# A change to a kernel

A Trainium2 kernel in raw Bass. Each change is traced through the code before it is run; then its result is given, and at the end why.

## The inputs

From the reference program:

~~~python
kernel_name = 'mk_xattn_seq_d2_seqx_r4_f62b4f'
~~~

The reference program's inputs, by name, type and shape:

~~~text
x: float32 [8, 256, 512]
ctx_2048: float32 [8, 256, 512]
mask_1x1xSxS2_fc1: float32 [1, 1, 256, 256]
mask_Bx1xSxS2_ff1: float32 [8, 1, 256, 256]
L0_xattn_ln1_s: float32 [512]
L0_xattn_ln1_b: float32 [512]
L0_xattn_w_qkv: float32 [512, 1536]
L0_xattn_b_qkv: float32 [1536]
L0_xattn_w_ao: float32 [512, 512]
L0_xattn_b_ao: float32 [512]
L0_xattn_ln2_s: float32 [512]
L0_xattn_ln2_b: float32 [512]
L0_xattn_w_q: float32 [512, 512]
L0_xattn_b_q: float32 [512]
L0_xattn_w_kv: float32 [512, 1024]
L0_xattn_b_kv: float32 [1024]
L0_xattn_w_co: float32 [512, 512]
L0_xattn_b_co: float32 [512]
L0_xattn_ln3_s: float32 [512]
L0_xattn_ln3_b: float32 [512]
L0_xattn_w1: float32 [512, 2048]
L0_xattn_b1: float32 [2048]
L0_xattn_w2: float32 [2048, 512]
L0_xattn_b2: float32 [512]
L1_xattn_ln1_w: float32 [512]
L1_xattn_ln1_b: float32 [512]
L1_xattn_ln2_w: float32 [512]
L1_xattn_ln2_b: float32 [512]
L1_xattn_maa_x: float32 [512]
L1_xattn_maa_w1: float32 [512, 160]
L1_xattn_maa_w2: float32 [5, 32, 512]
L1_xattn_maa_stack: float32 [1, 5, 512]
L1_xattn_time_decay: float32 [512]
L1_xattn_td_w1: float32 [512, 64]
L1_xattn_td_w2: float32 [64, 512]
L1_xattn_u: float32 [32, 16, 1]
L1_xattn_Wr: float32 [512, 512]
L1_xattn_Wk: float32 [512, 512]
L1_xattn_Wv: float32 [512, 512]
L1_xattn_Wg: float32 [512, 512]
L1_xattn_Wo: float32 [512, 512]
L1_xattn_gn_w: float32 [512]
L1_xattn_gn_b: float32 [512]
L1_xattn_ffn_maa_k: float32 [512]
L1_xattn_ffn_maa_r: float32 [512]
L1_xattn_Wfk: float32 [512, 512]
L1_xattn_Wfr: float32 [512, 512]
L1_xattn_Wfv: float32 [512, 512]
~~~

## The kernel

This version passes the check below. Parts that the changes do not touch are left out, as marked.

~~~python
from contextlib import ExitStack
import concourse.bass as bass
from concourse import mybir
F32 = mybir.dt.float32
ALU = mybir.AluOpType
ACT = mybir.ActivationFunctionType
AX_X = mybir.AxisListType.X
P = 128
BATCH, SEQ, DM = 8, 256, 512
TT = SEQ // P
CG = DM // P
NH, HD = 16, 32
# ... lines 13 to 21 left out
MIX = 5
MIX_RANK = 32
DECAY_RANK = 64
# ... lines 25 to 28 left out
V_PARTS = 4
V_ROWS = HS // V_PARTS
class Tally:
    def __init__(self, sem, per, unit=1, by=None):
        self.sem, self.per, self.unit, self.by = sem, per, unit, by
# ... lines 34 to 41 left out
def attention_block(nc, sems, T, keep, x2_dram, x3_dram):
    with ExitStack() as ctx:
        def sb(name, *shape):
            return ctx.enter_context(nc.sbuf_tensor("a_" + name, list(shape), F32))
        def sem(name):
            return sems.enter_context(nc.semaphore("a_" + name))
# ... lines 48 to 81 left out
        S = psum("S", HPG, TT * SEQ)
# ... lines 83 to 111 left out
        weights_in = sem("weights_in")
# ... lines 113 to 194 left out
        N_WEIGHT_DMAS, N_BIAS_DMAS = 4, 2
# ... lines 196 to 207 left out
        def _(sp):
# ... lines 209 to 307 left out
            for name, tile in (("w_ao", w_ao), ("w_q", w_q), ("w_kv", w_kv), ("w_co", w_co)):
                sp.dma_start(tile[:, :, :], T[name].rearrange("(c p) n -> p c n", p=P)).then_inc(weights_in, 16)
# ... lines 310 to 392 left out
        def _(pe):
            pe.wait_ge(consts_made, 2)
            class Filler:
# ... lines 396 to 410 left out
                def turn(self, name, k, src):
                    bank, full = self.claim(name, k)
                    for c in range(2):
                        for a in range(TT):
                            col = (2 * (k % 2) + c) * P
                            last = nc.tensor.transpose(bank[:, c * SEQ + a * P:c * SEQ + (a + 1) * P],
                                                       src[:, a * DM + col:a * DM + col + P], ident[:, :])
                    last.then_inc(full, 1)
                def project_T(self, name, k, w, col, actT, reads=None):
                    bank, full = self.claim(name, k, reads)
# ... lines 421 to 425 left out
                    last.then_inc(full, 1)
                def project(self, name, a, w, col, actT, reads=None):
                    bank, full = self.claim(name, a, reads)
# ... lines 429 to 431 left out
                    last.then_inc(full, 1)
# ... lines 433 to 472 left out
                def ff1(self, i):
                    w1 = self.ff_weights(1, i // 2)
                    bank, full = self.claim("f1", i, ("hT3", 1, 0) if i == 0 else None)
                    for m in range(2):
                        col = (2 * (i % 2) + m) * P
# ... lines 478 to 480 left out
                    last.then_inc(full, 1)
                def ff2(self, i):
# ... lines 483 to 486 left out
                    bank, full = self.claim(name, k, ("f1", 2 * quarter + 1, earlier) if a == 0 else None)
# ... lines 488 to 490 left out
                    last.then_inc(full, 1)
            def scores(quad, masked=None):
# ... lines 493 to 498 left out
                for a in range(TT):
                    for j in range(HPG):
                        rows = slice(j * HD, (j + 1) * HD)
                        last = nc.tensor.matmul(S[:, j, a * SEQ:(a + 1) * SEQ], qT[rows, at, g, a * P:(a + 1) * P],
                                                kT[rows, at, g, :], start=True, stop=True)
# ... lines 504 to 531 left out
            def iteration(t):
# ... lines 533 to 589 left out
                if self_ and not cross:
                    pe.wait_ge(weights_in, 16 * N_WEIGHT_DMAS)
# ... lines 592 to 659 left out
        def _(dve):
# ... lines 661 to 668 left out
            def ln_apply(d, st, src):
# ... lines 670 to 672 left out
                for a in range(TT):
                    last = nc.vector.tensor_scalar(h[:, a * DM:(a + 1) * DM], src[:, a * DM:(a + 1) * DM],
                                                   meanvar[:, a, 0:1], rstd[:, a:a + 1], ALU.subtract, ALU.mult)
                last.then_inc(h_made[st].sem, 1)
            def take_q(d, name, at, bias, k):
                dve.wait_ge(*g_filled(d, name, k))
                for m in range(2):
                    last = nc.vector.tensor_scalar(qT[:, at, 2 * k + m, :], g_bank(name, k)[:, m * SEQ:(m + 1) * SEQ],
                                                   vec[:, vi[bias], 2 * k + m:2 * k + m + 1], None, ALU.add)
# ... lines 682 to 686 left out
            def take_self_out(d, k, xc_read):
# ... lines 688 to 692 left out
                nc.vector.tensor_tensor(x[:, k * DM:(k + 1) * DM], g_bank("ao", k)[:, :],
                                        xb[:, k * DM:(k + 1) * DM], ALU.add).then_inc(g_taken["self", "dve"].sem, 1)
                dve.wait_ge(*g_emptied(d, "ao", k))
                ln_half("self", x, k)
            def take_cross_out(d, k):
# ... lines 698 to 701 left out
                nc.vector.tensor_tensor(xo[:, k * DM:(k + 1) * DM], g_bank("co", k)[:, :],
                                        xc[:, k * DM:(k + 1) * DM], ALU.add).then_inc(g_taken["out", "dve"].sem, 1)
            def take_context(quad):
                at, g, d = quad
                dve.wait_ge(o_full[at].sem, o_full[at].at(d, g + 1))
                nc.vector.tensor_scalar(ctxT[:, at, g, :], O[:, 0:SEQ], vec[:, vi["b_v2" if at else "b_v1"], g:g + 1],
                                        None, ALU.add).then_inc(o_taken[at].sem, 1)
            def mask_scores(quad):
                at, g, d = quad
                dve.wait_ge(s_full[at].sem, s_full[at].at(d, g + 1))
                for pair in range(2):
                    last = nc.vector.scalar_tensor_tensor(out=score[:, 2 * pair:2 * pair + 2, :], in0=S[:, 2 * pair:2 * pair + 2, :],
                                                          scalar=-SCORE_SCALE,
                                                          in1=mask[:, at:at + 1, :].to_broadcast([P, 2, TT * SEQ]),
                                                          op0=ALU.mult, op1=ALU.mult)
                last.then_inc(s_taken[at].sem, 1)
            def find_lows(quad):
# ... lines 719 to 721 left out
                for j in range(HPG):
                    for a in range(TT):
                        sc = score[:, j, a * SEQ:(a + 1) * SEQ]
                        last = nc.vector.tensor_tensor_reduce(sc, sc, fill[:, at, a * SEQ:(a + 1) * SEQ], 1.0, 3.0e38,
                                                              ALU.add, ALU.min, low[:, HPG * g + j, a:a + 1])
# ... lines 727 to 733 left out
            def take_ff2(i):
# ... lines 735 to 742 left out
                nc.vector.tensor_tensor(y, g_bank(name, k)[:, :], y, ALU.add)\
                    .then_inc(g_taken[G_TILES[place[name][k]][0], "dve"].sem, 1)
            def fill_mask(at):
                return nc.vector.tensor_scalar(fill[:, at, :], mask[:, at, :], -MASKED, MASKED, ALU.mult, ALU.add)
# ... lines 747 to 880 left out
        def _(act):
# ... lines 882 to 887 left out
            def take_T(d, name, k, dst, scale, bias):
                act.wait_ge(*g_filled(d, name, k))
                bank = g_bank(name, k)
                if scale is None and bias is None:
                    last = nc.scalar.activation(dst[:, 2 * k:2 * k + 2, :].rearrange("p c t -> p (c t)"),
                                                bank[:, :], ACT.Copy)
                else:
                    for m in range(2):
                        c = 2 * k + m
                        last = nc.scalar.activation(dst[:, c, :], bank[:, m * SEQ:(m + 1) * SEQ], ACT.Identity,
# ... lines 898 to 1020 left out
def vectors_b(T):
    for f in range(MIX):
        T[f"stack{f}"] = T["maa_stack"][0, f, :]
    T["u_flat"] = T["u"].rearrange("h s a -> (h s a)")
    T["vecs_b"] = ["m_ln1_w", "m_ln1_b", "m_ln2_w", "m_ln2_b", "maa_x", "time_decay", "u_flat", "gn_w", "gn_b",
                   "ffn_maa_k", "ffn_maa_r", "ln3_s", "ln3_b"] + [f"stack{f}" for f in range(MIX)]
def recurrent_block(nc, sems, T, keep, x2_dram, x3_dram, out_dram):
    with ExitStack() as ctx:
        def sb(name, *shape):
            return ctx.enter_context(nc.sbuf_tensor("b_" + name, list(shape), F32))
        def sem(name):
            return sems.enter_context(nc.semaphore("b_" + name))
# ... lines 1033 to 1040 left out
        W |= {n: shared[i] for n, i in SHARED.items()}
        w_early = keep["w_early"]
        w_ring = [w_early[:, :, i * DM:(i + 1) * DM] for i in range(2)]
# ... lines 1044 to 1052 stand in the diff
                              "u_head", "same_quad", "state_rows", "stateT"))
        x2, xf = (keep[n][:, :].rearrange("p (a n) -> p a n", a=TT) for n in ("x_early", "enc_early"))
        hTf = keep["hT_early"]
        xa = sb("xa", P, TT, DM)
        xaT = sb("xaT", P, CG, SEQ + 1)
# ... lines 1058 to 1065 stand in the diff
        meanvar = sb("meanvar", P, 3, TT, 2)
        std = sb("std", P, 3, TT)
        rstd = sb("rstd", P, 3, TT)
# ... lines 1069 to 1086 left out
        TILES = {
            "a": [("xaT", "act")] * 2 + [("t1", "act")] + [("mix0", "dve"), ("mix1", "dve")] * 2
            + [("k", "act")] * 2 + [("td1", "act")] + [("mix2", "dve"), ("mix3", "dve")] * 2 + [("td2", "act")] * 2
            + [("v", "act")] * 2 + [("r", "act")] * 2 + [("mix4", "dve")] * 2
# ... lines 1091 to 1094 left out
        where, full, taken = {}, {}, {}
        for part_name, tiles in TILES.items():
# ... lines 1097 to 1100 left out
            full[part_name] = Tally(sem(f"{part_name}_full"), sum(t is not None for t in tiles), by="pe")
# ... lines 1102 to 1116 left out
        def tile(name, k):
            if name in place:
                return BANKS["f"][place[name][k] % 2]
            which, n = where[name][k]
            return BANKS[which][n % len(BANKS[which])]
        def upto(which, n, who):
            return sum(t is not None and who in (None, t[1]) for t in TILES[which][:n + 1])
        def filled(b, name, k):
# ... lines 1125 to 1129 left out
            return full[which].sem, full[which].at(b, upto(which, n, None))
# ... lines 1131 to 1145 left out
        def full_sem(name):
            if name in place:
                return f_full[F_TILES[place[name][0]][0]].sem
            return full[where[name][0][0]].sem
        def empty_sem(name):
            if name in place:
                st, _, who = F_TILES[place[name][0]]
                return f_taken[st, who].sem
            which, n = where[name][0]
            return taken[which][TILES[which][n][1]].sem
# ... lines 1156 to 1173 left out
            def f_emptied(self, back, m):
                st, name, _ = F_TILES[m]
                return emptied(self.base - STAGES.index(st) - back, name, place[name].index(m))
# ... lines 1177 to 1183 stand in the diff
        ring_in = [Tally(sem(f"ring_in{i}"), len(FF_STEPS) // 2, 16) for i in range(2)]
        shared_in = {n: Tally(sem("in_" + n), 1, 16) for n in SHARED}
# ... lines 1186 to 1196 left out
        mix_made = Tally(sem("mix_made"), MIX)
# ... lines 1198 to 1237 left out
        def col(name, c):
            return vec[:, vi[name], c:c + 1]
# ... lines 1240 to 1248 left out
        def scan_rows(s):
            return o_dram[s, :, :].rearrange("(h u j) (e t) -> j e h u t", h=N_HEADS, j=JCOLS, e=2)
# ... lines 1251 to 1258 stand in the diff
                rows = v_dram[s, :, :].rearrange("(h q j) t -> h q (j t)", q=V_PARTS, j=V_ROWS)[:, part:part + 1, :]
                sp.dma_start(vs[:, part % 2, :, :].rearrange("p j t -> p (j t)"),
                             rows.to_broadcast([N_HEADS, IQ, V_ROWS * SEQ])).then_inc(vs_in[part].sem, 16)
# ... lines 1262 to 1283 left out
            def body(t):
# ... lines 1285 to 1387 left out
                if a is not None:
                    put(a, "g", 1, g_dram, gT[:, :, :], g_out)
                    put(a, "bonus", 1, bv_dram, mixed[:, 0, :, :], bv_out)
# ... lines 1391 to 1402 left out
                    sp.dma_start(x3_dram[f, :, :].rearrange("(a p) n -> p a n", p=P), xf[:, :, :])\
                        .then_inc(x3_out.sem, 16)
            x2_in.done(sp, 2)
# ... lines 1406 to 1423 stand in the diff
            for tally in (bv_out, g_out, o_out, out_out):
                tally.prime(sp)
            pipeline(sp, body)
# ... lines 1427 to 1433 stand in the diff
                pool.wait_ge(*emptied(a, f"mix{f}", 1))
                alone(pool)
                nc.gpsimd.tensor_tensor(mixed[:, f % 2, :, :], mixed[:, f % 2, :, :], xaT[:, :, 1:SEQ + 1], ALU.add)\
                    .then_inc(mix_made.sem, 1)
            def body(t):
                l, f, a, s, d = t.stages()
                if f is not None:
# ... lines 1441 to 1447 left out
                    nc.gpsimd.tensor_tensor(xf[:, :, :], x2[:, :, :], b2_all[:, :, :].to_broadcast([P, TT, DM]), ALU.add)\
                        .then_inc(xf_made.sem, 1)
                if a is not None:
                    pool.wait_ge(*emptied(a, "xaT", 1))
                    alone(pool)
                    nc.gpsimd.tensor_tensor(sx[:, :, :], xaT[:, :, 0:SEQ], xaT[:, :, 1:SEQ + 1], ALU.subtract)\
# ... lines 1454 to 1458 left out
                if s is not None and s != LAST:
# ... lines 1460 to 1462 left out
                    nc.gpsimd.tensor_tensor(o[:, :, :], o[:, :, :], bv[:, :, :], ALU.add).then_inc(o_made.sem, 1)
                if a is not None and f is not None:
                    add_xa(a, 4)
                if s is not None and s != LAST:
                    pool.wait_ge(rstd_made.sem, rstd_made.at(s, 1))
                    alone(pool)
                    nc.gpsimd.tensor_tensor(o[:, :, :], o[:, :, :], sq[:, :, :], ALU.mult).then_inc(y_made.sem, 1)
# ... lines 1470 to 1475 left out
        def _(pe):
# ... lines 1477 to 1496 left out
            def ff1(t, f, i):
# ... lines 1498 to 1500 left out
                bank = claim(t, "f1", i)
                for m in range(2):
                    col_ = (2 * (i % 2) + m) * P
                    for cg in range(CG):
                        last = nc.tensor.matmul(bank[:, m * SEQ:(m + 1) * SEQ], w1[:, cg, col_:col_ + P], hTf[:, cg, :],
                                                start=(cg == 0), stop=(cg == CG - 1))
                last.then_inc(full_sem("f1"), 1)
            def ff2(t, f, i):
                quarter, at = i // 2, i % 2
                w2 = ff_weights(f, 2, quarter)
                bank = claim(t, "f2", i, place["f1"][2 * quarter + 1] if at == 0 else None)
                for cg in range(CG):
                    last = nc.tensor.matmul(bank[:, :], f1T(quarter, cg)[:, at * P:(at + 1) * P], w2[:, cg, :],
                                            start=(cg == 0), stop=(cg == CG - 1))
                last.then_inc(full_sem("f2"), 1)
            def turn(b, name, src, t=None):
                for k in range(2):
# ... lines 1518 to 1526 left out
                    last.then_inc(full_sem(name), 1)
            def project_T(b, name, w, act, tiles=range(2)):
                for k in tiles:
# ... lines 1530 to 1535 left out
                    last.then_inc(full_sem(name), 1)
            def project(b, name, w, act):
                for a in range(TT):
# ... lines 1539 to 1542 left out
                    last.then_inc(full_sem(name), 1)
            def by_group(b, name, weight_of, act_of):
                for k in range(2):
                    pe.wait_ge(*bank_free(b, name, k))
                    for m in range(2):
                        last = nc.tensor.matmul(tile(name, k)[:, m * SEQ:(m + 1) * SEQ], weight_of(2 * k + m),
                                                act_of(2 * k + m), start=True, stop=True)
                    last.then_inc(full_sem(name), 1)
            def mix_pair(a, fs, k):
                if fs[0] == 0 and k == 0:
                    pe.wait_ge(*emptied(a, "t1", 0))
                for f in fs:
                    pe.wait_ge(*bank_free(a, f"mix{f}", k))
                for m in range(2):
                    c = 2 * k + m
# ... lines 1558 to 1576 stand in the diff
                if u % (STEPS // 2) == 0:
                    pe.wait_ge(osum_made.sem, osum_made.at(s, u // (STEPS // 2)))
                for i in range(IROWS):
                    for j in range(JCOLS):
                        for e in range(2):
                            m = 2 * j + e
                            last = nc.tensor.matmul(bank[m * N_HEADS:(m + 1) * N_HEADS, at:at + SEQ // 2],
# ... lines 1584 to 1587 left out
            def group_norm_last(s):
# ... lines 1589 to 1603 left out
                for a in range(TT):
                    output(sx, a, range(CG), True, False)
                pe.wait_ge(o_in.sem, o_in.at(s, 1))
                for k in range(2):
                    deviation(o, k, False).then_inc(full_sem("dev"), 1)
                pe.wait_ge(*emptied(s, "bonus", 1))
                for k in range(2):
# ... lines 1611 to 1614 left out
                    last.then_inc(full_sem("var"), 1)
                for k in range(2):
                    pe.wait_ge(yg_made.sem, yg_made.at(s, k + 1))
                    for a in range(TT):
                        last = output(o, a, (2 * k, 2 * k + 1), False, True)
                        if k == 1:
                            last.then_inc(full_sem("wo"), 1)
            def first_weights():
                pe.wait_ge(weights_made, 1)
                pe.wait_ge(weights_in, 16 * N_WEIGHT_DMAS)
# ... lines 1625 to 1627 left out
            def body(t):
# ... lines 1629 to 1644 left out
                    pe.wait_ge(xr_made.sem, xr_made.at(d, 2))
                    project(d, "rr", W["Wfr"], g)
                if a is not None:
# ... lines 1648 to 1659 stand in the diff
                    mix_pair(a, (0, 1), 0)
                if d is not None:
                    pe.wait_ge(kk_made.sem, kk_made.at(d, 1))
# ... lines 1663 to 1671 left out
                if a is not None:
                    first_weights()
                    pe.wait_ge(mix_made.sem, mix_made.at(a, 1))
# ... lines 1675 to 1684 stand in the diff
                if s is not None:
                    add_rows(s, 5)
                if f is not None:
# ... lines 1688 to 1692 left out
                if a is not None:
                    pe.wait_ge(*emptied(a, "td1", 0))
                    by_halves(a, "td2", DECAY_RANK, lambda rows, cg: td_w2[rows, cg * P:(cg + 1) * P],
                              lambda rows: tdt[rows, :])
# ... lines 1697 to 1700 left out
                if a is not None:
                    pe.wait_ge(mix_made.sem, mix_made.at(a, 3))
                    project_T(a, "v", loaded("Wv", a), mixed[:, 0, :, :])
# ... lines 1704 to 1706 left out
                    add_rows(s, 7)
                if a is not None:
# ... lines 1709 to 1715 stand in the diff
                    ff1(t, f, 5)
                def gate(tiles):
                    pe.wait_ge(mix_made.sem, mix_made.at(a, 5))
                    project_T(a, "g", loaded("Wg", a), mixed[:, 0, :, :], tiles)
# ... lines 1720 to 1731 left out
                if a is not None:
# ... lines 1733 to 1735 left out
                    by_group(a, "bonus", lambda cg: u_head[:, cg, :], lambda cg: mixed[:, 1, cg, :])
# ... lines 1737 to 1759 left out
            for tally in full.values():
# ... lines 1761 to 1763 left out
        def _(dve):
# ... lines 1765 to 1768 left out
            for cg in range(CG):
                last = nc.vector.tensor_scalar(u_head[:, cg, :], same_head[:, :], col("u_flat", cg), None, ALU.mult)
# ... lines 1771 to 1775 left out
            def step(s, u):
# ... lines 1777 to 1783 left out
                nc.vector.tensor_tensor(slot[:, :, :, 1:SEQ + 1],
                                        ks[:, :, :].unsqueeze(1).to_broadcast([P, JCOLS, IROWS, SEQ]),
                                        vs[:, u // 2 % 2, u % 2 * JCOLS:(u % 2 + 1) * JCOLS, :].unsqueeze(2)
                                        .to_broadcast([P, JCOLS, IROWS, SEQ]), ALU.mult).then_inc(kv_made.sem, 1)
# ... lines 1788 to 1792 left out
                for j in range(JCOLS):
                    x_ = flat(slot[:, j, :, :])
                    last = nc.vector.tensor_tensor_scan(x_, flat(ws[:, :, :]), x_, 0.0, ALU.mult, ALU.add)
# ... lines 1796 to 1800 left out
                nc.vector.tensor_tensor(x_, x_, rs[:, :, :].unsqueeze(1).to_broadcast([P, JCOLS, IROWS, SEQ]),
                                        ALU.mult).then_inc(weighed.sem, 1)
            def shift(a, f, k):
                dve.wait_ge(*filled(a, f"mix{f}", k))
                if f == 0 and k == 0:
                    dve.wait_ge(bv_out.sem, bv_out.at(a, 0))
                for m in range(2):
                    c = 2 * k + m
                    last = nc.vector.scalar_tensor_tensor(out=mixed[:, f % 2, c, :],
                                                          in0=tile(f"mix{f}", k)[:, m * SEQ:(m + 1) * SEQ],
                                                          scalar=col(f"stack{f}", c), in1=sx[:, c, :],
                                                          op0=ALU.add, op1=ALU.mult)
                last.then_inc(empty_sem(f"mix{f}"), 1)
# ... lines 1814 to 1824 left out
            def ln_apply(b, i, src, dst, links, std_made, h_made):
# ... lines 1826 to 1828 left out
                for a in range(TT):
                    last = nc.vector.tensor_scalar(dst[:, a, :], src[:, a, :], meanvar[:, i, a, 0:1], rstd[:, i, a:a + 1],
                                                   ALU.subtract, ALU.mult)
                last.then_inc(h_made.sem, 1)
            def finish_last(s):
                dve.wait_ge(yn_made.sem, yn_made.at(s, 2))
                for k in range(2):
                    dve.wait_ge(*emptied(s, "dev", k))
                    nc.vector.tensor_tensor(flat(o[:, 2 * k:2 * k + 2, :]), tile("dev", k)[:, :],
                                            flat(g[:, 2 * k:2 * k + 2, :]), ALU.mult).then_inc(y_made.sem, 1)
                for k in range(2):
# ... lines 1840 to 1842 left out
                    nc.vector.tensor_tensor(x_, x_, flat(sq[:, 2 * k:2 * k + 2, :]), ALU.mult).then_inc(yg_made.sem, 1)
                dve.wait_ge(xr_in.sem, xr_in.at(s, 1))
                for k in range(TT):
                    dve.wait_ge(*filled(s, "wo", k))
                    nc.vector.tensor_tensor(xr[:, k, :], tail_tile("wo", k)[:, :], xr[:, k, :], ALU.add)\
                        .then_inc(empty_sem("wo"), 1)
# ... lines 1849 to 1856 left out
                for k in range(2):
                    dve.wait_ge(*emptied(s, "xcT", k))
                    two = slice(2 * k, 2 * k + 2)
# ... lines 1860 to 1862 left out
                    for cg in (2 * k, 2 * k + 1):
                        last = nc.vector.scalar_tensor_tensor(out=bv[:, cg, :], in0=sx2[:, cg, :],
                                                              scalar=col("ffn_maa_k", cg), in1=xcT[:, cg, 1:SEQ + 1],
                                                              op0=ALU.mult, op1=ALU.add)
                last.then_inc(xr_made.sem, 1)
                for cg in range(CG):
                    last = nc.vector.scalar_tensor_tensor(out=g[:, cg, :], in0=sx2[:, cg, :],
                                                          scalar=col("ffn_maa_r", cg), in1=xcT[:, cg, 1:SEQ + 1],
                                                          op0=ALU.mult, op1=ALU.add)
                last.then_inc(xr_made.sem, 1)
            def take_ff2(f, i):
# ... lines 1874 to 1879 left out
                nc.vector.tensor_tensor(xf[:, at, :], tile("f2", i)[:, :], xf[:, at, :], ALU.add)\
                    .then_inc(empty_sem("f2"), 1)
            def body(t):
# ... lines 1883 to 1891 left out
                if a is not None:
                    dve.wait_ge(sx_made.sem, sx_made.at(a, 1))
                    for cg in range(CG):
                        last = nc.vector.scalar_tensor_tensor(out=z[:, cg, :], in0=sx[:, cg, :],
                                                              scalar=col("maa_x", cg), in1=xaT[:, cg, 1:SEQ + 1],
                                                              op0=ALU.mult, op1=ALU.add)
# ... lines 1898 to 1904 left out
                if d is not None:
                    dve.wait_ge(*emptied(d, "rr", 1))
                    for k in range(TT):
                        dve.wait_ge(*filled(d, "kv", k))
                        x_ = flat(o[:, 2 * k:2 * k + 2, :])
                        nc.vector.scalar_tensor_tensor(out=x_, in0=x_, scalar=1.0, in1=tile("kv", k)[:, :],
                                                       op0=ALU.add, op1=ALU.mult).then_inc(empty_sem("kv"), 1)
                        if d == LAST:
                            dve.wait_ge(*emptied(d, "kv", k))
                            nc.vector.scalar_tensor_tensor(out=xr[:, k, :], in0=x_, scalar=0.5, in1=xr[:, k, :],
                                                           op0=ALU.mult, op1=ALU.add).then_inc(out_made.sem, 1)
                if a is not None:
                    shift_pair(a, (0, 1), 1)
                if d is not None and d != LAST:
                    dve.wait_ge(*emptied(d, "kv", 1))
                    x_ = xr[:, :, :].rearrange("p a n -> p (a n)")
                    nc.vector.scalar_tensor_tensor(out=x_, in0=flat(o[:, :, :]), scalar=0.5, in1=x_, op0=ALU.mult,
                                                   op1=ALU.add).then_inc(out_made.sem, 1)
# ... lines 1923 to 1945 left out
                if a is not None:
# ... lines 1947 to 1949 left out
                    nc.vector.tensor_tensor(mixed[:, 1, :, :], kT[:, :, :], rT[:, :, :], ALU.mult).then_inc(rk_made.sem, 1)
                    step(a, 0)
                    for k in range(2):
                        dve.wait_ge(tanh_g.sem, tanh_g.at(a, k + 1))
                        x_ = flat(gT[:, 2 * k:2 * k + 2, :])
                        nc.vector.scalar_tensor_tensor(out=x_, in0=x_, scalar=1.0, in1=tile("g", k)[:, :],
                                                       op0=ALU.add, op1=ALU.mult).then_inc(empty_sem("g"), 1)
                    for k in range(2):
                        dve.wait_ge(*filled(a, "bonus", k))
                        nc.vector.tensor_tensor(flat(mixed[:, 0, 2 * k:2 * k + 2, :]), tile("bonus", k)[:, :],
                                                flat(vT[:, 2 * k:2 * k + 2, :]), ALU.mult)\
                            .then_inc(empty_sem("bonus"), 1)
# ... lines 1962 to 1964 left out
                if s is not None:
# ... lines 1966 to 1968 left out
                    nc.vector.scalar_tensor_tensor(out=flat(o[:, :, :]), in0=flat(o[:, :, :]), scalar=0.5,
                                                   in1=flat(g[:, :, :]), op0=ALU.mult, op1=ALU.mult)\
# ... lines 1971 to 1975 left out
                if s is not None:
                    for k in range(TT):
                        dve.wait_ge(*filled(s, "wo", k))
                        nc.vector.tensor_tensor(xr[:, k, :], tile("wo", k)[:, :], xr[:, k, :], ALU.add)\
                            .then_inc(empty_sem("wo"), 1)
# ... lines 1981 to 1990 left out
                if s is not None:
                    dve.wait_ge(sx2_made.sem, sx2_made.at(s, 1))
                    for dst, name in ((bv, "ffn_maa_k"), (g, "ffn_maa_r")):
                        for cg in range(CG):
                            last = nc.vector.scalar_tensor_tensor(out=dst[:, cg, :], in0=sx2[:, cg, :],
                                                                  scalar=col(name, cg), in1=xcT[:, cg, 1:SEQ + 1],
                                                                  op0=ALU.mult, op1=ALU.add)
# ... lines 1998 to 2005 left out
        def _(act):
# ... lines 2007 to 2014 left out
            def take_ln(b, name, dst, scale, bias, which):
                nc.scalar.copy(dst[:, :, 0:1], stateT[:, :, bass.ds(2 * b + which, 1)])
                for k in range(2):
                    act.wait_ge(*filled(b, name, k))
                    for m in range(2):
                        cg = 2 * k + m
                        last = nc.scalar.activation(dst[:, cg, 1:SEQ + 1], tile(name, k)[:, m * SEQ:(m + 1) * SEQ],
                                                    ACT.Identity, bias=col(bias, cg), scale=col(scale, cg))
                    last.then_inc(empty_sem(name), 1)
            def take(a, name, dst, dram_):
                for k in range(2):
# ... lines 2026 to 2028 left out
                    nc.scalar.activation(flat(dst[:, 2 * k:2 * k + 2, :]), tile(name, k)[:, :], ACT.Copy).then_inc(empty_sem(name), 1)
# ... lines 2030 to 2040 left out
            def take_rows(s, half):
                act.wait_ge(y_summed.sem, y_summed.at(s, (half + 1) * STEPS // 2))
                if half == 0:
                    act.wait_ge(o_out.sem, o_out.at(s, 0))
                nc.scalar.activation(flat(osum[:, STEPS // 2 * half:STEPS // 2 * (half + 1), :]), YS[:, :], ACT.Copy)\
# ... lines 2046 to 2052 left out
            def store_half(s, half, tiles):
                act.wait_ge(osum_made.sem, osum_made.at(s, half + 1))
                alone(act)
                us = slice(STEPS // 2 * half, STEPS // 2 * (half + 1))
# ... lines 2057 to 2059 left out
            def gates_last(s):
# ... lines 2061 to 2063 left out
                for dst, name in ((sx, "gn_b"), (g, "gn_w")):
                    for cg in range(CG):
                        last = nc.scalar.activation(dst[:, cg, :], z[:, cg, :], ACT.Copy, scale=col(name, cg))
                last.then_inc(yn_made.sem, 1)
            def group_norm_last(s):
                nc.scalar.activation(std[:, 0, :], eps_col[:, :].to_broadcast([P, TT]), ACT.Ln)
                for k in range(2):
                    act.wait_ge(*filled(s, "dev", k))
                    nc.scalar.activation(flat(sq[:, 2 * k:2 * k + 2, :]), tile("dev", k)[:, :], ACT.Square)\
                        .then_inc(empty_sem("dev"), 1)
                for k in range(2):
                    act.wait_ge(*filled(s, "var", k))
                    nc.scalar.activation(flat(sq[:, 2 * k:2 * k + 2, :]), tail_tile("var", k)[:, :], ACT.Ln,
                                         bias=eps_col[:, :]).then_inc(empty_sem("var"), 1)
# ... lines 2078 to 2081 left out
            def gelu(f, i):
# ... lines 2083 to 2087 left out
                last.then_inc(empty_sem("f1"), 1)
            def take_hidden(l):
                for k in range(2):
                    act.wait_ge(*filled(l, "hT3", k))
                    for m in range(2):
                        cg = 2 * k + m
                        last = nc.scalar.activation(hTf[:, cg, :], tile("hT3", k)[:, m * SEQ:(m + 1) * SEQ],
                                                    ACT.Identity, bias=col("ln3_b", cg), scale=col("ln3_s", cg))
                    last.then_inc(empty_sem("hT3"), 1)
            def body(t):
# ... lines 2098 to 2104 left out
                if d is not None:
                    for k in range(2):
                        act.wait_ge(*filled(d, "kk", k))
                        nc.scalar.activation(flat(sq[:, 2 * k:2 * k + 2, :]), tile("kk", k)[:, :], ACT.Relu)\
                            .then_inc(empty_sem("kk"), 1)
# ... lines 2110 to 2117 left out
                if d is not None:
                    for k in range(TT):
                        act.wait_ge(*filled(d, "rr", k))
                        nc.scalar.activation(flat(o[:, 2 * k:2 * k + 2, :]), tile("rr", k)[:, :], ACT.Tanh, scale=0.5)\
# ... lines 2122 to 2128 stand in the diff
                    take_rows(s, 0)
                    if s == LAST:
                        store_half(s, 0, range(JMOD))
# ... lines 2132 to 2134 left out
                    begin(s, 6)
                if f is not None and d is not None:
                    gelu(f, 2)
# ... lines 2138 to 2144 stand in the diff
                    begin(s, 7)
                if a is not None:
                    for k in range(2):
                        act.wait_ge(*filled(a, "td2", k))
                        if k == 0:
                            act.wait_ge(kwvr_out["w"].sem, kwvr_out["w"].at(a, 0))
                        for m in range(2):
                            cg = 2 * k + m
                            last = nc.scalar.activation(wT[:, cg, 1:SEQ + 1], tile("td2", k)[:, m * SEQ:(m + 1) * SEQ],
                                                        ACT.Exp, bias=col("time_decay", cg))
                        last.then_inc(empty_sem("td2"), 1)
                    act.wait_ge(*emptied(a, "td2", 1))
                    nc.scalar.activation(wT[:, :, 1:SEQ + 1], wT[:, :, 1:SEQ + 1], ACT.Exp, scale=-1.0)\
                        .then_inc(w_made.sem, 1)
                    act.wait_ge(w_made.sem, w_made.at(a, 1))
                    alone(act)
                    act.dma_start(w_dram[a, :, :].rearrange("(c p) t -> p c t", p=P), wT[:, :, :])\
# ... lines 2162 to 2185 left out
                if s is not None and s != LAST:
# ... lines 2187 to 2190 left out
                    for k in range(2):
                        nc.scalar.activation(flat(o[:, 2 * k:2 * k + 2, :]), tile("dev", k)[:, :], ACT.Copy)\
                            .then_inc(empty_sem("dev"), 1)
                    act.wait_ge(*filled(s, "var", 1))
                    for k in range(2):
                        nc.scalar.activation(flat(sq[:, 2 * k:2 * k + 2, :]), tile("var", k)[:, :], ACT.Ln,
                                             bias=eps_col[:, :]).then_inc(empty_sem("var"), 1)
                    act.wait_ge(*emptied(s, "var", 1))
                    nc.scalar.activation(sq[:, :, :], sq[:, :, :], ACT.Exp, scale=-0.5).then_inc(rstd_made.sem, 1)
                if a is not None:
                    for k in range(2):
# ... lines 2202 to 2204 left out
                        nc.scalar.activation(flat(gT[:, 2 * k:2 * k + 2, :]), tile("g", k)[:, :], ACT.Tanh, scale=0.5)\
                            .then_inc(tanh_g.sem, 1)
                if s is not None and s != LAST:
                    act.wait_ge(y_made.sem, y_made.at(s, 1))
                    for cg in range(CG):
                        last = nc.scalar.activation(o[:, cg, :], o[:, cg, :], ACT.Identity, bias=col("gn_b", cg),
                                                    scale=col("gn_w", cg))
# ... lines 2212 to 2230 left out
    def sb(name, *shape):
        return ctx.enter_context(nc.sbuf_tensor("k_" + name, list(shape), F32))
# ... lines 2233 to 2252 left out
_INPUTS |= {n: "L1_xattn_" + n for n in ("maa_x", "maa_w1", "maa_w2", "maa_stack", "time_decay", "td_w1", "td_w2", "u",
# ... lines 2254 to 2261 left out
    arrays, T = {}, {}
# ... lines 2263 to 2266 left out
        T[name] = nc.dram_tensor(f"in_{name}_dram", a.shape, mybir.dt.from_np(a.dtype), kind="ExternalInput").ap()
# ... lines 2268 to 2273 left out
~~~

## The check

Each version is built for the chip and then run in the instruction-level simulator with its race detector on. The run must end, and the outputs must be finite and agree with the reference within bounds. A version can fail by a data race, a semaphore race, a deadlock, NaN or inf, wrong values, a read of memory that it has not written, or a refusal by the build. The simulator fills memory that was never written with NaN and refuses most reads of bytes that still belong to an earlier tile. The race detector takes semaphore waits and drains, with what follows from them, as order. Queue order serves between TensorE's matmuls and transposes, except in the row-tile case below; on another engine it does not order a compute instruction's write after an earlier compute instruction's read, whatever the distance. It also counts as data races, when nothing orders them, two engines on one PSUM bank and 32-partition quadrant, reads included; two matmuls from different row tiles of one tiling mode into one bank and quadrant; and two Pool instructions in which different Q7 cores both read or both write the same 16 partitions, the cores being counted from each operand's start partition. A wait on an engine's compute instruction covers its earlier compute instructions. Most reads of SBUF or PSUM bytes last written under another tensor's name are refused, padding included.

## Change 1, to the kernel above

~~~diff
--- before.py
+++ after.py
@@ -1044,9 +1044,9 @@
         def f1T(quarter, cg):
             at = 2 * DM + quarter % 2 * SEQ
             return w_early[:, cg, at:at + SEQ]
-        maa_w1 = sb("maa_w1", P, CG, 2 * P)
+        maa_w1 = sb("maa_w1", P, CG, MIX * MIX_RANK)
         maa_w2 = sb("maa_w2", P, 2, DM)
-        td_w1 = sb("td_w1", P, CG, P)
+        td_w1 = sb("td_w1", P, CG, DECAY_RANK)
         td_w2 = sb("td_w2", P, DM)
         vec, b1_col, b2_all, ident, eps_col, same_head, mean_head, dev_head, u_head, same_quad, state_rows, stateT = (
             keep[n] for n in ("vec_b", "b1_col", "b2_all", "ident", "eps_col", "same_head", "mean_head", "dev_head",
@@ -1058,8 +1058,9 @@
         sx = sb("sx", P, CG, SEQ)
         mixed = sb("mixed", P, 2, CG, SEQ)
         z = sb("z", P, CG, SEQ)
-        t1 = sb("t1", P, 2, SEQ)
-        tdt = sb("tdt", P, SEQ)
+        t1 = sb("t1", P, SEQ)
+        t1_last = sb("t1_last", 2 * MIX_RANK, SEQ // 2)
+        tdt = sb("tdt", P, SEQ // 2)
         kT, vT, rT, gT = (sb(n, P, CG, SEQ) for n in ("kT", "vT", "rT", "gT"))
         wT = sb("wT", P, CG, SEQ + 1)
         stats = sb("stats", P, 3, TT, 6)
@@ -1177,7 +1178,6 @@
         STAGES = "lfasd"
         maa_in = sem("maa_in")
         weights_in = sem("weights_in")
-        pads_made = sem("pads_made")
         state_turned = sem("state_turned")
         state_kept = sem("state_kept")
         x2_in = Tally(sem("x2_in"), 1, 16)
@@ -1251,8 +1251,8 @@
         def flat(ap):
             return ap.rearrange("p c t -> p (c t)")
         block = ctx.enter_context(nc.Block())
-        N_MAA_DMAS = 5
-        N_WEIGHT_DMAS = 4 + 2
+        N_MAA_DMAS = 4
+        N_WEIGHT_DMAS = 3 + 2
         @block.sync
         def _(sp):
             def load_part(s, part):
@@ -1406,18 +1406,12 @@
             x3_out.done(sp, 1)
             for tally in ring_in:
                 sp.sem_inc(tally.sem, tally.at(1, 1))
-            sp.wait_ge(pads_made, 1)
-            sp.dma_start(maa_w1[:, :, 0:MIX * MIX_RANK], T["maa_w1"].rearrange("(c p) n -> p c n", p=P))\
-                .then_inc(maa_in, 16)
-            sp.dma_start(maa_w1[:, :, MIX * MIX_RANK:(MIX + 1) * MIX_RANK],
-                         T["maa_w1"].rearrange("(c p) n -> p c n", p=P)[:, :, (MIX - 1) * MIX_RANK:MIX * MIX_RANK])\
-                .then_inc(maa_in, 16)
+            sp.dma_start(maa_w1[:, :, :], T["maa_w1"].rearrange("(c p) n -> p c n", p=P)).then_inc(maa_in, 16)
             sp.dma_start(maa_w2[:, 0, :], T["maa_w2"][0:4, :, :].rearrange("f d n -> (f d) n")).then_inc(maa_in, 16)
             for half in range(2):
                 sp.dma_start(maa_w2[half * MIX_RANK:(half + 1) * MIX_RANK, 1, :], T["maa_w2"][4, :, :]).then_inc(maa_in, 16)
+            sp.dma_start(td_w1[:, :, :], T["td_w1"].rearrange("(c p) n -> p c n", p=P)).then_inc(weights_in, 16)
             for half in range(2):
-                sp.dma_start(td_w1[:, :, half * DECAY_RANK:(half + 1) * DECAY_RANK],
-                             T["td_w1"].rearrange("(c p) n -> p c n", p=P)).then_inc(weights_in, 16)
                 sp.dma_start(td_w2[half * DECAY_RANK:(half + 1) * DECAY_RANK, :], T["td_w2"]).then_inc(weights_in, 16)
             for name in ("Wr", "Wfr"):
                 sp.dma_start(W[name][:, :, :], T[name].rearrange("(c p) n -> p c n", p=P)).then_inc(weights_in, 16)
@@ -1427,7 +1421,6 @@
             sp.wait_ge(out_out.sem, out_out.at(LAST, TT))
         @block.gpsimd
         def _(pool):
-            nc.gpsimd.memset(maa_w1[:, :, :], 0.0).then_inc(pads_made, 1)
             nc.gpsimd.memset(wT[:, :, 0:1], 0.0)
             xf_made.done(pool, 1)
             def add_xa(a, f):
@@ -1558,19 +1551,29 @@
                     for f in fs:
                         rows = slice(f * MIX_RANK, (f + 1) * MIX_RANK)
                         last = nc.tensor.matmul(tile(f"mix{f}", k)[:, m * SEQ:(m + 1) * SEQ],
-                                                maa_w2[rows, 0, c * P:(c + 1) * P], t1[rows, 0, :], start=True, stop=True)
+                                                maa_w2[rows, 0, c * P:(c + 1) * P], t1[rows, :], start=True, stop=True)
                         if m == 1:
                             last.then_inc(full_sem(f"mix{f}"), 1)
             def by_halves(b, name, rank, weight_of, act_of):
                 for k in range(2):
                     pe.wait_ge(*bank_free(b, name, k))
                 for m in range(2):
-                    for k in range(2):
-                        rows = slice(k * rank, (k + 1) * rank)
-                        last = nc.tensor.matmul(tile(name, k)[:, m * SEQ:(m + 1) * SEQ], weight_of(rows, 2 * k + m),
-                                                act_of(rows), start=True, stop=True)
-                        if m == 1:
-                            last.then_inc(full_sem(name), 1)
+                    for n in range(2):
+                        for k in range(2):
+                            half = (n + k) % 2
+                            rows = slice(half * rank, (half + 1) * rank)
+                            at = m * SEQ + half * (SEQ // 2)
+                            last = nc.tensor.matmul(tile(name, k)[:, at:at + SEQ // 2], weight_of(rows, 2 * k + m),
+                                                    act_of(rows), start=True, stop=True)
+                            if m == 1 and n == 1:
+                                last.then_inc(full_sem(name), 1)
+            def narrow(bank, at, rank, weight_of, act):
+                for cg in range(CG):
+                    for half in range(2):
+                        last = nc.tensor.matmul(bank[half * rank:(half + 1) * rank, at:at + SEQ // 2], weight_of(cg),
+                                                act[:, cg, half * (SEQ // 2):(half + 1) * (SEQ // 2)],
+                                                start=(cg == 0), stop=(cg == CG - 1))
+                return last
             def add_rows(s, u):
                 bank, at = YS, SEQ // 2 * (u % (STEPS // 2))
                 pe.wait_ge(weighed.sem, weighed.at(s, u + 1))
@@ -1648,12 +1651,11 @@
                     pe.wait_ge(z_made.sem, z_made.at(a, 1))
                     pe.wait_ge(maa_in, 16 * N_MAA_DMAS)
                     pe.wait_ge(*bank_free(a, "t1", 0))
-                    for m in range(2):
-                        for cg in range(CG):
-                            last = nc.tensor.matmul(tile("t1", 0)[:, m * SEQ:(m + 1) * SEQ],
-                                                    maa_w1[:, cg, m * P:(m + 1) * P], z[:, cg, :],
-                                                    start=(cg == 0), stop=(cg == CG - 1))
-                    last.then_inc(full_sem("t1"), 1)
+                    for cg in range(CG):
+                        nc.tensor.matmul(tile("t1", 0)[:, 0:SEQ], maa_w1[:, cg, 0:P], z[:, cg, :],
+                                         start=(cg == 0), stop=(cg == CG - 1))
+                    narrow(tile("t1", 0), SEQ, MIX_RANK, lambda cg: maa_w1[:, cg, P:P + MIX_RANK], z)\
+                        .then_inc(full_sem("t1"), 1)
                 if s is not None:
                     add_rows(s, 3)
                 if a is not None:
@@ -1675,10 +1677,8 @@
                     project_T(a, "k", loaded("Wk", a), mixed[:, 0, :, :])
                     pe.wait_ge(mix_made.sem, mix_made.at(a, 2))
                     pe.wait_ge(*bank_free(a, "td1", 0))
-                    for cg in range(CG):
-                        last = nc.tensor.matmul(tile("td1", 0)[:, 0:SEQ], td_w1[:, cg, :], mixed[:, 1, cg, :],
-                                                start=(cg == 0), stop=(cg == CG - 1))
-                    last.then_inc(full["a"].sem, 1)
+                    narrow(tile("td1", 0), 0, DECAY_RANK, lambda cg: td_w1[:, cg, :], mixed[:, 1, :, :])\
+                        .then_inc(full["a"].sem, 1)
                     mix_pair(a, (2, 3), 0)
                 if f is not None:
                     ff1(t, f, 3)
@@ -1709,7 +1709,7 @@
                     pe.wait_ge(mix_made.sem, mix_made.at(a, 4))
                     project_T(a, "r", W["Wr"], mixed[:, 1, :, :])
                     by_halves(a, "mix4", MIX_RANK, lambda rows, cg: maa_w2[rows, 1, cg * P:(cg + 1) * P],
-                              lambda rows: t1[rows, 1, :])
+                              lambda rows: t1_last[rows, :])
                 if s is not None and f is None:
                     add_rows(s, 7)
                 if f is not None:
@@ -2122,7 +2122,8 @@
                             .then_inc(empty_sem("rr"), 1)
                 if a is not None:
                     act.wait_ge(*filled(a, "t1", 0))
-                    nc.scalar.activation(t1[:, :, :], tile("t1", 0)[:, :].rearrange("p (m t) -> p m t", m=2), ACT.Tanh)\
+                    nc.scalar.activation(t1[:, :], tile("t1", 0)[:, 0:SEQ], ACT.Tanh)
+                    nc.scalar.activation(t1_last[:, :], tile("t1", 0)[0:2 * MIX_RANK, SEQ:SEQ + SEQ // 2], ACT.Tanh)\
                         .then_inc(empty_sem("t1"), 1)
                 if s is not None:
                     begin(s, 5)
@@ -2138,7 +2139,7 @@
                 if a is not None:
                     take(a, "k", kT, k_dram)
                     act.wait_ge(*filled(a, "td1", 0))
-                    nc.scalar.activation(tdt[:, :], tile("td1", 0)[:, 0:SEQ], ACT.Tanh).then_inc(empty_sem("td1"), 1)
+                    nc.scalar.activation(tdt[:, :], tile("td1", 0)[:, 0:SEQ // 2], ACT.Tanh).then_inc(empty_sem("td1"), 1)
                 if f is not None:
                     gelu(f, 3)
                 if s is not None:
~~~

### Trace

1. The hunks in order.
 - `maa_w1` narrows from 256 to 160 columns, `td_w1` from 128 to 64.
 - `t1` becomes [128, 256]; `t1_last` is new, [64, 128]; `tdt` shrinks to [128, 128].
 - The semaphore `pads_made` goes.
 - `N_MAA_DMAS` goes 5 to 4, `N_WEIGHT_DMAS` 6 to 5.
 - sync: one `maa_w1` load instead of two, one `td_w1` load instead of two, no wait on `pads_made`.
 - gpsimd: the memset of `maa_w1` goes.
 - PE: `mix_pair` indexes `t1[rows, :]`; `by_halves` gains a loop over `n` and writes half-width outputs; `narrow` is new.
 - PE body: t1 is one full-width group plus `narrow`; td1 is `narrow`; mix4 reads `t1_last`.
 - ACT: two Tanh instructions for t1, and a 128-column Tanh for td1.

2. Do the DMA counts match? On `maa_in`: `maa_w1` once, `maa_w2[:, 0, :]` once, two halves of `maa_w2[.., 1, :]`, which is 4. PE waits for `16 * N_MAA_DMAS` = 64. On `weights_in`: `td_w1` once, `td_w2` twice, `Wr` and `Wfr`, which is 5, so 80. Both equal the new constants, and only the full count is waited for.

3. Does a removed wait leave something open? `pads_made` had one declaration, one increment and one wait among the printed lines, and all three go. It ordered the memset before the loads into the same bytes. The new load `maa_w1[:, :, :]` covers all 4 x 160 columns, and `td_w1[:, :, :]` all 4 x 64, so no pad column is left unwritten. The pool's `memset(wT[:, :, 0:1], 0.0)` followed the removed increment, so that increment never vouched for it.

4. The t1 bank. The first group writes columns 0:256 on 128 partitions from `maa_w1[:, cg, 0:P]`, cg 0 to 3, stop at 3. Then `narrow(..., SEQ, MIX_RANK, ...)` with rank 32 writes `bank[0:32, 256:384]` from tokens 0:128 and `bank[32:64, 256:384]` from tokens 128:256, alternating. Could the start of half 1 clear half 0's partial sum? The Trainium skill's PSUM page says a first matmul clears written-bits over the whole bank, but only on the quadrants that it writes. Half 0 lies in quadrant 0 and half 1 in quadrant 1. The clear does reach columns 0:256 of those quadrants, but that group has ended, and only bits are cleared, not data. Weight columns `P:P + 32` are 128:160, within 160. Contraction uses all 128 partitions, so there are no different row tiles here. This holds.

5. td1 through `narrow` at rank 64: outputs `bank[0:64, 0:128]` and `bank[64:128, 0:128]`, quadrants 0-1 and 2-3, so interleaved groups stay apart. Together they fill 128 partitions x 128 columns, which is exactly what the `tdt` Tanh reads. No unwritten PSUM is read.

6. ACT on t1. The first Tanh reads columns 0:256 on 128 partitions; the second reads `[0:64, 256:384]`, the written part. Shapes are [64, 128] on both sides. Only the second increments `empty_sem("t1")`. Is the first covered? A wait on an engine's compute instruction covers its earlier compute instructions, so `emptied(a, "t1", 0)` in `mix_pair` covers both writes. The later read of `t1_last` in mix4 is on PE after that wait. One increment per bank also keeps the tally unchanged.

7. Does the token arithmetic of `by_halves` come out? `t1_last` rows 0:32 hold tokens 0:128, rows 32:64 tokens 128:256. For half 1, `rows` is 32:64 and `at` is m * 256 + 128, so tokens 128:256 land in the right columns. `maa_w2[rows, 1, ..]` holds the same weights in both halves, and so does `td_w2`. Values are right. Signals: at m = 1, n = 1 each of k = 0 and k = 1 increments once, as before.

8. Which row tile writes which bank in `by_halves`? Formerly `rows = slice(k * rank, (k + 1) * rank)` gave bank k only row tile k. Now, for td2 with rank 64 and m = 0:
 - n=0, k=0: half 0, rows 0:64, `tile("td2", 0)[:, 0:128]`.
 - n=0, k=1: half 1, rows 64:128, `tile("td2", 1)[:, 128:256]`.
 - n=1, k=0: half 1, rows 64:128, `tile("td2", 0)[:, 128:256]`.
 - n=1, k=1: half 0, rows 0:64, `tile("td2", 1)[:, 0:128]`.
 With m = 1 the columns move by 256, in the same banks. So `tile("td2", 0)` receives matmuls from row tile 0 and from row tile 64, each over 128 output partitions, that is in all four quadrants.

9. Does anything order the pair (n=0, k=0) and (n=1, k=0)? The only waits in the function are `pe.wait_ge(*bank_free(b, name, k))`, both before the first matmul. No semaphore stands between the two. The columns are disjoint, but the check counts bank and quadrant: two matmuls from different row tiles of one tiling mode. Both have 64 contraction rows and 128 output columns, so they share a mode. Does queue order serve? Not across row tiles. The PSUM page likewise gives software the duty of synchronising row tiles that write one bank, and reports collisions for disjoint columns in general between engines and for two row tiles directly.

10. Does the `(n + k) % 2` alternation help? It puts the other bank between neighbours at n = 0, and row tile 64 runs (n=0, k=1) before (n=1, k=0). That orders two matmuls of the same row tile; it leaves (n=0, k=0) on row tile 0 unordered with (n=1, k=0). At the m boundary, (m=0, n=1, k=0) on row tile 64 meets (m=1, n=0, k=0) on row tile 0 in the same bank, with (n=1, k=1) between them on row tile 0. Again no wait exists. The TensorE page says matmuls complete in program order while tiles overlap, which does not keep them out of a bank at the same time.

11. mix4 repeats the pattern at rank 32: rows 0:32 and 32:64 both write `tile("mix4", 0)`. `mix_pair` does not: each f has its own tile and one row group.

12. Weighing. Counts, shapes, start flags, coverage and values close. The fault left is in `by_halves`: two row tiles into one PSUM bank and quadrant with no wait, met first at td2 in program order and again at mix4. It depends on no data and occurs whenever stage a runs. The forecast is a data race of the PSUM kind; the remaining doubt is whether the alternation spaces the pairs enough for the detector to see order.

Verdict before the run: it fails with a data race (chance of passing: 9 in 100).

### Result

The version failed with a data race.

~~~text
PsumBankConflict: PSUM bank conflict (core 0): PE WRITE(b_a_bank2) and the earlier PE WRITE(b_a_bank2) both use PSUM bank 4, partitions 0-31, and nothing orders them: the earlier instruction is PE instruction #3225 and engine PE is only synchronized with PE instructions through #3219. PSUM collision: two Tensor Engine matmuls from different row tiles (stationary operands at SBUF partitions 0 and 64, tiling mode 64x128) write the same PSUM bank quadrant (partitions 0-127 and 0-127) without ordering. The PE array runs different row tiles of one tiling mode concurrently; on trn2 this is NRT error 1004 (PSUM_COLLISION) at 4 or more fp32 columns per matmul and silently wrong sums at 1-2 columns.
Prior Instruction I-8754 :  PE Matmult wait:S[b_a_taken_dve]>=8 out=[dt.float32@b_a_bank2_set:[[512, 128], [1, 128]]] in=[dt.float32@b_tdt_set:[[128, 64], [1, 128]], dt.float32@b_td_w2_set:[[512, 64], [1, 128]]] start_tensor_calc=True stop_tensor_calc=True tile_size=(64, 128) tile_position=(0, 0) 
Current Instruction I-8756 :  PE Matmult out=[dt.float32@b_a_bank2_set+128:[[512, 128], [1, 128]]] in=[dt.float32@b_tdt_set+8192:[[128, 64], [1, 128]], dt.float32@b_td_w2_set+32768:[[512, 64], [1, 128]]] start_tensor_calc=True stop_tensor_calc=True tile_size=(64, 128) tile_position=(64, 0) 
~~~

## Trying a fix

Steps 8 and 9 found it: I-8754, n=0, k=0, on `tdt` rows 0:64, and I-8756, n=1, k=0, on rows 64:128 at column 128, both write `b_a_bank2`, PSUM bank 4. Giving bank k only row tile k cures td2 and mix4.

~~~diff
--- before.py
+++ after.py
@@ -1558,14 +1558,12 @@
                 for k in range(2):
                     pe.wait_ge(*bank_free(b, name, k))
-                for m in range(2):
-                    for n in range(2):
-                        for k in range(2):
-                            half = (n + k) % 2
-                            rows = slice(half * rank, (half + 1) * rank)
-                            at = m * SEQ + half * (SEQ // 2)
-                            last = nc.tensor.matmul(tile(name, k)[:, at:at + SEQ // 2], weight_of(rows, 2 * k + m),
-                                                    act_of(rows), start=True, stop=True)
-                            if m == 1 and n == 1:
-                                last.then_inc(full_sem(name), 1)
+                for cg in range(CG):
+                    at = cg * (SEQ // 2)
+                    for k in range(2):
+                        rows = slice(k * rank, (k + 1) * rank)
+                        last = nc.tensor.matmul(tile(name, k)[:, at:at + SEQ // 2], weight_of(rows, cg),
+                                                act_of(rows), start=True, stop=True)
+                        if cg == CG - 1:
+                            last.then_inc(full_sem(name), 1)
             def narrow(bank, at, rank, weight_of, act):
                 for cg in range(CG):
@@ -1805,9 +1803,13 @@
                 if f == 0 and k == 0:
                     dve.wait_ge(bv_out.sem, bv_out.at(a, 0))
-                for m in range(2):
-                    c = 2 * k + m
-                    last = nc.vector.scalar_tensor_tensor(out=mixed[:, f % 2, c, :],
-                                                          in0=tile(f"mix{f}", k)[:, m * SEQ:(m + 1) * SEQ],
-                                                          scalar=col(f"stack{f}", c), in1=sx[:, c, :],
+                if f == MIX - 1:
+                    width, first, groups = SEQ // 2, k * (SEQ // 2), range(CG)
+                else:
+                    width, first, groups = SEQ, 0, range(2 * k, 2 * k + 2)
+                for n, c in enumerate(groups):
+                    last = nc.vector.scalar_tensor_tensor(out=mixed[:, f % 2, c, first:first + width],
+                                                          in0=tile(f"mix{f}", k)[:, n * width:(n + 1) * width],
+                                                          scalar=col(f"stack{f}", c),
+                                                          in1=sx[:, c, first:first + width],
                                                           op0=ALU.add, op1=ALU.mult)
                 last.then_inc(empty_sem(f"mix{f}"), 1)
@@ -2150,7 +2152,8 @@
                         if k == 0:
                             act.wait_ge(kwvr_out["w"].sem, kwvr_out["w"].at(a, 0))
-                        for m in range(2):
-                            cg = 2 * k + m
-                            last = nc.scalar.activation(wT[:, cg, 1:SEQ + 1], tile("td2", k)[:, m * SEQ:(m + 1) * SEQ],
+                        at = k * (SEQ // 2)
+                        for cg in range(CG):
+                            last = nc.scalar.activation(wT[:, cg, 1 + at:1 + at + SEQ // 2],
+                                                        tile("td2", k)[:, cg * (SEQ // 2):(cg + 1) * (SEQ // 2)],
                                                         ACT.Exp, bias=col("time_decay", cg))
                         last.then_inc(empty_sem("td2"), 1)
~~~

Each bank now holds one token half of all four channel groups, 4 x 128 = 512 columns, written by one row tile. The td2 Exp and the mix4 shift read that layout, and semaphore counts and space stay unchanged. The fill signal for mix4 still follows the v projection's reads. The main risk is that a left-out line takes mix4 other than through `shift`, which is unlikely; a fault hidden behind the first is the smaller doubt. Chance of passing: 86 in 100.

The patched version passed the check.

The run confirms that bank k written only by row tile k leaves no conflict, at td2 or at mix4; the patched version was not run on a chip. The patch cures the fault with no added wait and keeps the narrow layout. It gives up wide reads: the first td2 Exp and the mix4 shift take eight 128-column instructions each, formerly four of 256. That mix4 is taken only through `shift` was a guess at left-out lines, and the pass agrees with it.

## Why change 1 failed

The deciding rule, in the message and on the Trainium skill's PSUM page: different row tiles of one tiling mode must not write one bank and quadrant unordered, and queue order does not serve between them. Before the change, `rows = slice(k * rank, (k + 1) * rank)` tied bank k to row tile k, which protected these lines.

A chip could be harmed too: the PSUM page reports error 1004 measured at 4 or more fp32 columns per matmul, and these have 128.

The trace in hindsight. Steps 8 and 9 decided it: the table of row tiles per bank, and the finding that no wait stands between the two matmuls. The run settles the doubt left in step 12: alternating banks gives the detector no order. Step 10's m-boundary pair and step 11's mix4 were not reported, since the check stopped at td2; likely the same fault, and the patched version removes both.

To carry over. When a change splits matmuls over row groups of the contraction, list for every PSUM bank which stationary start partitions write it; two different ones of one tiling mode in one quadrant need an order made between them, such as a semaphore wait, and alternating banks is no substitute.
